# A change to a kernel

A Trainium2 kernel in Tile for eight cores. Each change is traced through the code before it is run; then its result is given, and at the end why.

## The inputs

From the reference program:

~~~python
kernel_name = 'mk_prb_d1_jaxref_r8_6e9a6e'
~~~

The reference program's inputs, by name, type and shape, before any split over the cores:

~~~text
L0_attn_x: bfloat16 [16, 256, 256]
L0_attn_wq: bfloat16 [256, 256]
L0_attn_wk: bfloat16 [256, 256]
L0_attn_wv: bfloat16 [256, 256]
L0_attn_wo: bfloat16 [256, 256]
L0_attn_fq1_w: bfloat16 [16, 16]
L0_attn_fq1_b: bfloat16 [16]
L0_attn_fq2_w: bfloat16 [16, 16]
L0_attn_fq2_b: bfloat16 [16]
L0_attn_fk1_w: bfloat16 [16, 16]
L0_attn_fk1_b: bfloat16 [16]
L0_attn_fk2_w: bfloat16 [16, 16]
L0_attn_fk2_b: bfloat16 [16]
L0_attn_norm_w: bfloat16 [16]
L0_ffn_router_w: bfloat16 [8, 256]
L0_ffn_gate_w: bfloat16 [8, 512, 256]
L0_ffn_up_w: bfloat16 [8, 512, 256]
L0_ffn_down_w: bfloat16 [8, 256, 512]
~~~

## The kernel

This version passes the check below.

~~~python
from contextlib import ExitStack
from concourse import mybir
from concourse.kernels.custom_comms.operand import get_peer_info
from concourse.libnrt import PhysicalAddress
from concourse.replica_groups import logical_to_physical_core_id
BF = mybir.dt.bfloat16
F32 = mybir.dt.float32
ALU = mybir.AluOpType
ACTF = mybir.ActivationFunctionType
AX = mybir.AxisListType
ENG = mybir.EngineType
ALL = ("core_a", "core_b", "hbm")
GROUPS = [list(range(8))]
CAP = 128
WIN = 76
def input_shard_spec():
    return {
        "L0_attn_x": (ALL, None, None),
        "L0_ffn_gate_w": (ALL, None, None),
        "L0_ffn_up_w": (ALL, None, None),
        "L0_ffn_down_w": (ALL, None, None),
    }
def kernel(tc, ins, outs):
    nc = tc.nc
    V, S, G, T = nc.vector, nc.scalar, nc.gpsimd, nc.tensor
    x, out = ins["L0_attn_x"], outs[0]
    with tc.sbuf_pool(name="cst", bufs=1) as cp, tc.sbuf_pool(name="rot", bufs=2) as rp, tc.psum_pool(
        name="ps", bufs=4
    ) as pp, ExitStack() as es:
        order = es.enter_context(ExitStack())
        order.enter_context(tc.manual_schedule(engines={ENG.PE, ENG.DVE, ENG.Activation, ENG.Pool, ENG.SP}))
        def mm(shape, dt=F32):
            return pp.tile(shape, dt, name="mm", tag="mm", bufs=7)
        def sb(name, shape, dt=BF):
            return cp.tile(shape, dt, name=name)
        gw = sb("gw", [128, 4, 256])
        uw = sb("uw", [128, 4, 256])
        dw = sb("dw", [128, 2, 512])
        xs = sb("xs", [128, 4, 256])
        wn = sb("wn", [128, 4, 2, 256])
        fw = sb("fw", [16, 4, 16])
        fb = sb("fb", [16, 5])
        rw = sb("rw", [8, 256])
        nc.sync.dma_start(
            out=xs[:].rearrange("p (b s) d -> p b s d", b=2), in_=x[:, :, :].rearrange("b (s p) d -> p b s d", p=128)
        )
        S.dma_start(out=uw[:], in_=ins["L0_ffn_up_w"][0].rearrange("(a p) h -> p a h", p=128))
        nc.sync.dma_start(out=gw[:], in_=ins["L0_ffn_gate_w"][0].rearrange("(a p) h -> p a h", p=128))
        nc.sync.dma_start(out=rw[:], in_=ins["L0_ffn_router_w"][:, :])
        for i, n in enumerate(["fq1", "fq2", "fk1", "fk2"]):
            nc.sync.dma_start(out=fw[:, i, :], in_=ins[f"L0_attn_{n}_w"][:, :])
        for i, n in ((2, "wv"), (1, "wk"), (0, "wq"), (3, "wo")):
            (nc.sync if i == 3 else S).dma_start(
                out=wn[:, i], in_=ins[f"L0_attn_{n}"][:, :].rearrange("(a p) d -> p a d", p=128)
            )
        oall = [sb(f"oall{i}", [128, 8, 256]) for i in range(8)]
        ones = sb("ones", [128, 128])
        ident = sb("ident", [128, 128])
        rep = sb("rep", [16, 128])
        bd = sb("bd", [128, 128])
        bdq = sb("bdq", [128, 128])
        cmask = sb("cmask", [128, 64])
        upper = sb("upper", [128, 128])
        em4 = sb("em4", [128, 4], F32)
        emask = sb("emask", [128, 2], F32)
        lmask = sb("lmask", [128, 8, 8])
        mhalf = sb("mhalf", [128, 32], F32)
        slot = sb("slot", [128, CAP, 8])
        pslot = sb("pslot", [CAP, 1], F32)
        nupper = sb("nupper", [128, 128])
        last = sb("last", [1, 8])
        hot = sb("hot", [128, 4, CAP, 8])
        V.memset(ones[:], 1.0)
        V.memset(mhalf[:], -0.5)
        V.memset(em4[:], 1.0)
        V.memset(last[:], CAP - 1.0)
        V.memset(lmask[:], 1.0)
        for t in (2, 3):
            V.memset(oall[t][:], 0.0)
        def asel(o, i, pat, op, base, cm):
            G.affine_select(out=o, in_=i, pattern=pat, compare_op=op, fill=0.0, base=base, channel_multiplier=cm)
        asel(ident[:], ones[:], [[1, 128]], ALU.is_equal, 0, -1)
        G.dma_start(out=dw[:], in_=ins["L0_ffn_down_w"][0].rearrange("(a p) h -> p a h", p=128))
        for i, n in enumerate(["fq1_b", "fq2_b", "fk1_b", "fk2_b", "norm_w"]):
            G.dma_start(out=fb[:, i : i + 1], in_=ins[f"L0_attn_{n}"][:].unsqueeze(1))
        asel(rep[:], ones[0:16, :], [[0, 8], [1, 16]], ALU.is_equal, 0, -1)
        asel(bd[:], ones[:], [[-16, 8], [0, 16]], ALU.is_ge, 0, 1)
        asel(bd[:], bd[:], [[16, 8], [0, 16]], ALU.is_ge, 15, -1)
        def late_constants():
            asel(lmask[:], lmask[:], [[1, 8], [-1, 8]], ALU.is_gt, 0, 0)
            G.iota(slot[:], pattern=[[1, CAP], [0, 8]], base=1, channel_multiplier=0, allow_small_or_imprecise_dtypes=True)
            asel(upper[:], ones[:], [[1, 128]], ALU.is_gt, 0, -1)
            G.tensor_scalar_mul(nupper[:], upper[:], -1.0)
            for a in range(2):
                G.memset(vb[a * 64 : a * 64 + 64, :, :, 1 - a, :], 0.0)
            for t in range(2):
                G.memset(hot[:, t:4:2, slice(0, CAP - WIN) if t else slice(WIN, CAP)], 0.0)
            asel(em4[:], em4[:], [[-32, 4]], ALU.is_ge, 0, 1)
            asel(em4[:], em4[:], [[32, 4]], ALU.is_ge, 15, -1)
            G.iota(pslot[:], pattern=[[0, 1]], base=1, channel_multiplier=1, allow_small_or_imprecise_dtypes=True)
            for a in range(2):
                asel(cmask[a * 64 : a * 64 + 64, :], ones[a * 64 : a * 64 + 64, 0:64], [[1, 64]], ALU.is_ge, 0, -1)
        gum = sb("gum", [128, 4, 512])
        dm = sb("dm", [128, 4, 256])
        gua = sb("gua", [128, 8, 4, 512])
        da = sb("da", [128, 8, 4, 256])
        osb = sb("osb", [128, 4, 256])
        most = sb("most", [16, 1], F32)
        mosts = sb("mosts", [16, 8, 1], F32)
        def busy(n):
            ps = mm([128, 128])
            for _ in range(n):
                T.matmul(ps[:], lhsT=ones[:], rhs=ones[:], start=True, stop=True)
        st = sb("st", [128, 4, 6], F32)
        mv = sb("mv", [128, 4, 2], F32)
        rs = sb("rs", [128, 4], F32)
        nm = sb("nm", [128, 4], F32)
        nr = sb("nr", [128, 4], F32)
        xn = sb("xn", [128, 4, 256])
        xT = sb("xT", [128, 2, 512])
        xnT = sb("xnT", [128, 2, 512])
        rwT = sb("rwT", [128, 2, 8])
        nmsw = sb("nmsw", [128, 4, 8], F32)
        lg = sb("lg", [128, 4, 8], F32)
        pr = sb("pr", [128, 4, 8], F32)
        wk = sb("wk", [128, 4, 8], F32)
        wkb = sb("wkb", [128, 4, 8])
        keep = sb("keep", [128, 4, 8])
        slots = sb("slots", [128, 4, 8])
        mx = sb("mx", [128, 4], F32)
        sm = sb("sm", [128, 4], F32)
        gt = sb("gt", [128, 4, 8, 8])
        eq = sb("eq", [128, 4, 8, 8])
        ahead = sb("ahead", [128, 4, 8, 8], F32)
        def transposed(dst, src, eng):
            for k in range(2):
                ps = mm([128, 512], BF)
                for t in range(4):
                    T.transpose(ps[:, t * 128 : t * 128 + 128], src[:, t, k * 128 : k * 128 + 128], ident[:])
                eng[k](dst[:, k, :], ps[:])
        busy(22)
        for t in range(4):
            V.bn_stats(st[:, t, :], xs[:, t, :])
        for t in range(4):
            V.bn_aggr(mv[:, t, :], st[:, t, :])
        V.tensor_scalar_add(rs[:], mv[:, :, 1], 1e-5)
        G.tensor_tensor(out=rs[:], in0=rs[:], in1=mhalf[:, 0:4], op=ALU.pow)
        V.tensor_scalar_mul(nm[:], mv[:, :, 0], -1.0)
        transposed(xT, xs, (S.copy, V.tensor_copy))
        for w, src in enumerate((gw, uw)):
            for k in range(2):
                ps = mm([128, 512], BF)
                for a in range(4):
                    T.transpose(ps[:, a * 128 : a * 128 + 128], src[:, a, k * 128 : k * 128 + 128], ident[:])
                (V.tensor_copy if k else S.copy)(gum[:, w * 2 + k, :], ps[:])
        for c in range(2):
            ps = mm([128, 2, 256], BF)
            for a in range(2):
                for k in range(2):
                    T.transpose(
                        ps[:, a, k * 128 : k * 128 + 128],
                        dw[:, k, (2 * c + a) * 128 : (2 * c + a) * 128 + 128],
                        ident[:],
                    )
            (V.tensor_copy if c else S.copy)(dm[:, 2 * c : 2 * c + 2, :], ps[:])
        cc = es.enter_context(
            tc.collective(
                replica_groups=GROUPS, shared_outs=[gua[:], da[:], mosts[:]] + [o[:] for o in oall], sems=11
            )
        )
        def gather(dst, src, sem):
            i = cc.remote_dma_broadcast_einops(dst, src, remote_sem=sem, repeat="R p f -> S p R f")
            cc.wait_inc(sem, i, acquire=[dst])
        gather(gua[:].rearrange("p r a f -> p r (a f)"), gum[:].rearrange("p a f -> p (a f)"), cc.sems[0])
        gather(da[:].rearrange("p r a f -> p r (a f)"), dm[:].rearrange("p a f -> p (a f)"), cc.sems[1])
        ps = mm([128, 2, 8], BF)
        for k in range(2):
            T.transpose(ps[:, k, :], rw[:, k * 128 : k * 128 + 128], ident[0:8, 0:8])
        V.tensor_copy(rwT[:], ps[:])
        busy(6)
        V.tensor_tensor(out=nr[:], in0=nm[:], in1=rs[:], op=ALU.mult)
        psw = mm([128, 8])
        for k in range(2):
            T.matmul(psw[:], lhsT=ones[:], rhs=rwT[:, k], start=k == 0, stop=k == 1)
        psl = mm([128, 4, 8])
        for t in range(4):
            for k in range(2):
                T.matmul(psl[:, t], lhsT=xT[:, k, t * 128 : t * 128 + 128], rhs=rwT[:, k], start=k == 0, stop=k == 1)
        def wide(a):
            return a.unsqueeze(2).broadcast_to([128, 4, 8])
        def center():
            V.tensor_tensor(
                out=nmsw[:], in0=wide(nm[:]), in1=psw[:].unsqueeze(1).broadcast_to([128, 4, 8]), op=ALU.mult
            )
            V.tensor_tensor(out=lg[:], in0=psl[:], in1=nmsw[:], op=ALU.add)
        def choose(b):
            ts = slice(2 * b, 2 * b + 2)
            p, g, q = pr[:, ts], gt[:, ts], eq[:, ts]
            pj = p.unsqueeze(2).broadcast_to([128, 2, 8, 8])
            pe = p.unsqueeze(3).broadcast_to([128, 2, 8, 8])
            lm = lmask[:].unsqueeze(1).broadcast_to([128, 2, 8, 8])
            return [
                lambda: V.tensor_tensor(out=q, in0=pj, in1=pe, op=ALU.is_equal),
                lambda: V.tensor_tensor(out=g, in0=pj, in1=pe, op=ALU.is_gt),
                lambda: V.tensor_tensor(out=q, in0=q, in1=lm, op=ALU.mult),
                lambda: V.tensor_tensor(out=g, in0=g, in1=q, op=ALU.add),
                lambda: V.tensor_tensor(out=ahead[:, ts], in0=g, in1=pj, op=ALU.mult),
                lambda: V.tensor_reduce(out=wk[:, ts], in_=ahead[:, ts], axis=AX.X, op=ALU.add),
                lambda: V.tensor_single_scalar(keep[:, ts], wk[:, ts], 0.9, op=ALU.is_le),
                lambda: enlist(b),
                lambda: V.tensor_tensor(out=wkb[:, ts], in0=keep[:, ts], in1=p, op=ALU.mult),
            ]
        def enlist(b):
            ps = mm([128, 2, 8])
            T.matmul(ps[:, 0], lhsT=upper[:], rhs=keep[:, 2 * b], start=True, stop=True)
            T.matmul(ps[:, 1], lhsT=nupper[:], rhs=keep[:, 2 * b + 1], start=True, stop=False)
            T.matmul(ps[:, 1], lhsT=ones[0:1, :], rhs=last[:], start=False, stop=True)
            ts = slice(2 * b, 2 * b + 2)
            V.scalar_tensor_tensor(slots[:, ts], ps[:], 1.0, keep[:, ts], op0=ALU.add, op1=ALU.mult)
        slotT = sb("slotT", [16, 2, 128])
        rows = [nc.dram_tensor(f"slot_rows{b}", [16, 128], BF) for b in range(2)]
        every = sb("every", [CAP, 2, 16, 128])
        def tell(b):
            ps = mm([16, 128], BF)
            T.transpose(ps[:], slots[:, 2 * b : 2 * b + 2].rearrange("p t e -> p (t e)"), ident[:])
            V.tensor_copy(slotT[:, b], ps[:])
            nc.sync.dma_start(out=rows[b][:, :], in_=slotT[:, b])
            nc.sync.dma_start(out=every[:, b], in_=rows[b][:, :].unsqueeze(0).broadcast_to([CAP, 16, 128]))
        chain = iter(
            [
                center,
                lambda: V.tensor_tensor(out=lg[:], in0=lg[:], in1=wide(rs[:]), op=ALU.mult),
                lambda: V.tensor_reduce(out=mx[:], in_=lg[:], axis=AX.X, op=ALU.max),
                lambda: V.tensor_tensor(out=lg[:], in0=lg[:], in1=wide(mx[:]), op=ALU.subtract),
                lambda: S.activation(pr[:], lg[:], ACTF.Exp),
                lambda: V.tensor_reduce(out=sm[:], in_=pr[:], axis=AX.X, op=ALU.add),
                lambda: V.reciprocal(sm[:], sm[:]),
                lambda: V.tensor_tensor(out=pr[:], in0=pr[:], in1=wide(sm[:]), op=ALU.mult),
                *choose(0),
                *choose(1),
            ]
        )
        def router(n):
            for _ in range(n):
                next(chain)()
        frep = sb("frep", [16, 4, 8, 16])
        fbd = sb("fbd", [128, 4, 128])
        bias = sb("bias", [128, 5], F32)
        wt = sb("wt", [128, 5, 2, 256])
        wot = sb("wot", [128, 2, 256])
        q = sb("q", [128, 2, 512])
        kk = sb("kk", [128, 2, 512])
        qeo = sb("qeo", [128, 2, 2, 512])
        kt = sb("kt", [128, 4, 256])
        def fold(i, copy=S.copy):
            wi, f = ((0, 0), (0, 1), (1, 2), (1, 3), (2, None))[i]
            ps = mm([128, 2, 256])
            for k in range(2):
                for g in range(2):
                    T.matmul(
                        ps[:, k, g * 128 : g * 128 + 128],
                        lhsT=wn[:, wi, g, k * 128 : k * 128 + 128],
                        rhs=ident[:] if f is None else fbd[:, f],
                        start=True,
                        stop=True,
                    )
            copy(wt[:, i], ps[:])
        def project(dst, b, g):
            pa, pb = mm([128, 512]), mm([128, 512])
            for pt, i in ((pa, b), (pb, b + 1)):
                for k in range(2):
                    T.matmul(
                        pt[:],
                        lhsT=wt[:, i, k, g * 128 : g * 128 + 128],
                        rhs=xnT[:, k, :],
                        start=k == 0,
                        stop=k == 1,
                    )
            t1 = rp.tile([128, 512], BF, name="t1")
            S.activation(t1[:], pa[:], ACTF.Identity, bias=bias[:, b : b + 1])
            V.scalar_tensor_tensor(dst[:, g], pb[:], bias[:, b + 1 : b + 2], t1[:], op0=ALU.add, op1=ALU.mult)
        def values(t):
            ps = mm([128, 16, 16])
            for k in range(2):
                T.matmul(ps[:], lhsT=xnT[:, k, t * 128 : t * 128 + 128], rhs=wt[:, 4, k], start=k == 0, stop=k == 1)
            S.copy(vb[0:64, t, :, 0, :], ps[0:64])
            S.copy(vb[64:128, t, :, 1, :], ps[64:128])
        over = sb("over", [1, 1], mybir.dt.int32)
        def longest():
            ps = mm([16, 4, 8])
            for t in range(4):
                T.matmul(ps[:, t], lhsT=ones[:, 0:16], rhs=keep[:, t], start=True, stop=True)
            cnt = sb("cnt", [16, 4, 8], F32)
            pair = sb("pair", [16, 2, 8], F32)
            one_, two_ = sb("one_", [16, 1], F32), sb("two_", [16, 1], F32)
            V.tensor_copy(cnt[:], ps[:])
            V.tensor_tensor(out=pair[:], in0=cnt[:, 0:4:2], in1=cnt[:, 1:4:2], op=ALU.add)
            V.tensor_reduce(out=one_[:], in_=cnt[:], axis=AX.XY, op=ALU.max)
            V.tensor_reduce(out=two_[:], in_=pair[:], axis=AX.XY, op=ALU.max)
            V.scalar_tensor_tensor(most[:], one_[:], float(CAP - WIN), two_[:], op0=ALU.add, op1=ALU.max)
            gather(mosts[:], most[:], cc.sems[10])
        def overflow():
            V.tensor_reduce(out=over[:], in_=mosts[0:1], axis=AX.XY, op=ALU.max)
        spread = sb("spread", [CAP, 4, 8, 128])
        xe = sb("xe", [128, 2, 8, 2, CAP])
        ws = sb("ws", [CAP, 2, 8], F32)
        def window(t):
            return slice(CAP - WIN, CAP) if t % 2 else slice(0, WIN)
        def mark(t):
            w = window(t)
            V.tensor_tensor(
                out=hot[:, t, w],
                in0=slot[:, w],
                in1=slots[:, t].unsqueeze(1).broadcast_to([128, WIN, 8]),
                op=ALU.is_equal,
            )
        def route_x(b, e0):
            ps = mm([128, 2, 2, CAP])
            for e in range(2):
                for k in range(2):
                    for t in range(2):
                        w = window(t)
                        T.matmul(
                            ps[:, e, k, w],
                            lhsT=xn[:, 2 * b + t, k * 128 : k * 128 + 128],
                            rhs=hot[:, 2 * b + t, w, e0 + e],
                            start=e == 0 and k == 0 and t == 0,
                            stop=t == 1,
                            skip_group_check=True,
                        )
            (V.tensor_copy if e0 % 4 else S.copy)(xe[:, b, e0 : e0 + 2], ps[:])
        def route_w(b):
            ps = mm([CAP, 8])
            for e in range(8):
                for t in range(2):
                    T.matmul(
                        ps[:, e : e + 1],
                        lhsT=hot[:, 2 * b + t, :, e],
                        rhs=wkb[:, 2 * b + t, e : e + 1],
                        start=t == 0,
                        stop=t == 1,
                    )
            V.tensor_copy(ws[:, b], ps[:])
        def route_y(b):
            V.tensor_scalar(
                spread[:, 2 * b : 2 * b + 2].rearrange("p t e c -> p (t e) c"),
                every[:, b],
                pslot[:],
                None,
                op0=ALU.is_equal,
            )
        oT = sb("oT", [128, 2, 512])
        kvs = sb("kvs", [128, 2, 2, 3, 128])
        sT = sb("sT", [128, 2, 4, 2, 2, 2, 64])
        def states(b):
            for g in range(2):
                ps = mm([128, 3, 8, 16])
                for j in range(3):
                    for i in range(j + 1):
                        t, a = 2 * b + i // 2, i % 2
                        T.matmul(
                            ps[:, j],
                            lhsT=kt[:, t, g * 128 : g * 128 + 128],
                            rhs=vb[:, t, g * 8 : g * 8 + 8, a, :],
                            start=i == 0,
                            stop=i == j,
                        )
                V.tensor_tensor(
                    out=kvs[:, b, g],
                    in0=ps[:].rearrange("p j h e -> p j (h e)"),
                    in1=bd[:].unsqueeze(1).broadcast_to([128, 3, 128]),
                    op=ALU.mult,
                )
        def scores(b, half):
            pss = {r: mm([128, 2, 2, 2, 64]) for r in (2 * half, 2 * half + 1)}
            for tt in range(2):
                for g in range(2):
                    for a in range(2):
                        c0 = (2 * b + tt) * 128 + a * 64
                        for r in pss:
                            T.matmul(
                                pss[r][a * 64 : a * 64 + 64, tt, g],
                                lhsT=kk[r * 32 : r * 32 + 32, g, c0 : c0 + 64],
                                rhs=qeo[r * 32 : r * 32 + 32, g, :, c0 : c0 + 64],
                                start=True,
                                stop=True,
                            )
            for r in pss:
                V.tensor_tensor(
                    out=sT[:, b, r].rearrange("p a b c f -> p (a b c) f"),
                    in0=pss[r][:].rearrange("p a b c f -> p (a b c) f"),
                    in1=cmask[:].unsqueeze(1).broadcast_to([128, 8, 64]),
                    op=ALU.mult,
                )
        def heads(b):
            po = mm([128, 2, 16, 16])
            for tt in range(2):
                rows = po[tt * 64 : tt * 64 + 64]
                t = 2 * b + tt
                first = True
                for a in range(2):
                    j = 2 * tt + a
                    if j == 0:
                        continue
                    for g in range(2):
                        c0 = t * 128 + a * 64
                        T.matmul(
                            rows[:, a, g * 8 : g * 8 + 8],
                            lhsT=q[:, g, c0 : c0 + 64],
                            rhs=kvs[:, b, g, j - 1],
                            start=first,
                            stop=False,
                            skip_group_check=True,
                        )
                        first = False
                for h in range(16):
                    p, par = h // 2, h % 2
                    T.matmul(
                        rows[:, :, h, :],
                        lhsT=sT[:, b, p % 4, tt, p // 4, par, :],
                        rhs=vb[:, t, h],
                        start=False,
                        stop=h == 15,
                        skip_group_check=True,
                    )
            sq = rp.tile([128, 32, 16], F32, name="sq")
            ob = rp.tile([128, 32, 16], F32, name="ob")
            ms = rp.tile([128, 32], F32, name="ms")
            on = rp.tile([128, 2, 256], BF, name="on")
            pv = po[:].rearrange("p a h e -> p (a h) e")
            S.activation(sq[:], pv, ACTF.Square, scale=0.25)
            S.copy(ob[:], pv)
            V.tensor_reduce(out=ms[:], in_=sq[:], axis=AX.X, op=ALU.add)
            V.tensor_scalar_add(ms[:], ms[:], 1e-5)
            G.tensor_tensor(out=ms[:], in0=ms[:], in1=mhalf[:], op=ALU.pow)
            G.tensor_tensor(
                out=on[:].rearrange("p a (h e) -> p (a h) e", e=16),
                in0=ob[:],
                in1=ms[:].unsqueeze(2).broadcast_to([128, 32, 16]),
                op=ALU.mult,
            )
            return on
        def turn(b, on):
            ps = mm([128, 2, 2, 128], BF)
            for k in range(2):
                for a in range(2):
                    T.transpose(ps[:, k, a], on[:, a, k * 128 : k * 128 + 128], ident[:])
            for k in range(2):
                dst = oT[:, k, b * 256 : b * 256 + 256].rearrange("p (t a c) -> p a t c", t=2, a=2)
                V.tensor_copy(dst, ps[:, k].rearrange("p a (t c) -> p a t c", t=2))
        def hidden(e, xin):
            pg, pu = mm([128, 4, CAP]), mm([128, 4, CAP])
            for pt, o in ((pg, 0), (pu, 2)):
                for i in range(4):
                    for k in range(2):
                        T.matmul(
                            pt[:, i],
                            lhsT=gua[:, e, o + k, i * 128 : i * 128 + 128],
                            rhs=xin[:, k],
                            start=k == 0,
                            stop=k == 1,
                        )
            sg = rp.tile([128, 4, CAP], BF, name="sg")
            h = rp.tile([128, 4, CAP], BF, name="h", bufs=5)
            S.activation(sg[:], pg[:], ACTF.Silu)
            V.tensor_tensor(out=h[:], in0=pu[:], in1=sg[:], op=ALU.mult)
            return h
        def down(b, e, h):
            py = mm([CAP, 256])
            for i in range(4):
                T.matmul(py[:], lhsT=h[:, i], rhs=da[:, e, i], start=i == 0, stop=i == 3)
            y = rp.tile([CAP, 256], BF, name="y", bufs=5)
            S.activation(y[:], py[:], ACTF.Copy, scale=ws[:, b, e : e + 1])
            return y
        def scatter(b, e, y, acc):
            for t in range(2):
                T.matmul(
                    acc[:, t],
                    lhsT=spread[:, 2 * b + t, e],
                    rhs=y[:],
                    start=e == 0 and t == 0,
                    stop=e == 7,
                    skip_group_check=True,
                )
        def experts(b, after=()):
            acc = pp.tile([128, 2, 256], F32, name="acc", tag="acc", bufs=1)
            hs, ys = {}, {}
            back, lag = (3, 5) if b == 0 else (1, 2)
            for i in range(8 + lag):
                if i < 8:
                    hs[i] = hidden(i, xe[:, b, i])
                if 0 <= i - back < 8:
                    ys[i - back] = down(b, i - back, hs[i - back])
                if 0 <= i - lag:
                    scatter(b, i - lag, ys[i - lag], acc)
                for at, fn in after:
                    if at == i:
                        fn(acc)
            return acc
        def silu_table():
            one = sb("one", [1, 1], F32)
            S.activation(one[:], ones[0:1, 0:1], ACTF.Silu)
        def center_x(t):
            if t in (1, 2):
                S.activation(xn[:, t], xs[:, t], ACTF.Identity, bias=nr[:, t : t + 1], scale=rs[:, t : t + 1])
            else:
                G.tensor_scalar(xn[:, t], xs[:, t], nm[:, t : t + 1], rs[:, t : t + 1], op0=ALU.add, op1=ALU.mult)
        def queries(g):
            project(q, 0, g)
        def split_queries(g):
            for par in range(2):
                G.tensor_scalar_mul(qeo[:, g, par], q[:, g], emask[:, par : par + 1])
        def keys(t, copy):
            ps = mm([128, 2, 256], BF)
            for d in range(2):
                for g in range(2):
                    c0 = (t + d) * 128
                    T.transpose(ps[:, d, g * 128 : g * 128 + 128], kk[:, g, c0 : c0 + 128], ident[:])
            copy(kt[:, t : t + 2], ps[:])
        vb = sb("vb", [128, 4, 16, 2, 16])
        for t in (3, 2, 1, 0):
            center_x(t)
        S.copy(frep[:], fw[:].unsqueeze(2).broadcast_to([16, 4, 8, 16]))
        G.tensor_scalar_mul(bdq[:], bd[:], 0.25)
        late_constants()
        busy(4)
        router(1)
        router(3)
        psf = mm([128, 4, 128])
        for i in range(4):
            T.matmul(psf[:, i], lhsT=frep[:, i].rearrange("p a b -> p (a b)"), rhs=rep[:], start=True, stop=True)
        psb = mm([128, 5])
        T.matmul(psb[:], lhsT=rep[:], rhs=fb[:], start=True, stop=True)
        router(1)
        silu_table()
        transposed(xnT, xn, (V.tensor_copy, V.tensor_copy))
        V.tensor_tensor(
            out=fbd[:, 1:4], in0=psf[:, 1:4], in1=bd[:].unsqueeze(1).broadcast_to([128, 3, 128]), op=ALU.mult
        )
        router(1)
        V.tensor_copy(bias[:], psb[:])
        router(1)
        V.tensor_tensor(out=fbd[:, 0], in0=psf[:, 0], in1=bdq[:], op=ALU.mult)
        router(1)
        V.tensor_scalar_mul(bias[:, 0:1], bias[:, 0:1], 0.25)
        busy(6)
        fold(2)
        fold(3, V.tensor_copy)
        fold(4)
        fold(0)
        fold(1)
        router(5)
        project(kk, 2, 0)
        router(1)
        values(0)
        router(1)
        values(1)
        project(kk, 2, 1)
        router(1)
        mark(0)
        router(1)
        mark(1)
        queries(0)
        tell(0)
        values(2)
        values(3)
        queries(1)
        keys(0, S.copy)
        V.tensor_reduce(out=emask[:, 0:1], in_=em4[:], axis=AX.X, op=ALU.add)
        V.tensor_scalar(emask[:, 1:2], emask[:, 0:1], -1.0, 1.0, op0=ALU.mult, op1=ALU.add)
        split_queries(0)
        split_queries(1)
        for e in range(0, 8, 2):
            route_x(0, e)
        route_w(0)
        keys(2, V.tensor_copy)
        def weights_o():
            ps = mm([128, 2, 256], BF)
            for k in range(2):
                for o in range(2):
                    T.transpose(ps[:, k, o * 128 : o * 128 + 128], wn[:, 3, o, k * 128 : k * 128 + 128], ident[:])
            S.activation(wot[:], ps[:], ACTF.Copy, scale=bias[:, 4:5])
        on = {}
        def attend(b):
            on[b] = heads(b)
        ov = out[:, :, :].rearrange("(r b) (s p) d -> p b r s d", r=8, p=128)
        def project_out(b, acc, first):
            for t in range(2):
                for k in range(2):
                    T.matmul(
                        acc[:, t],
                        lhsT=oT[:, k, (2 * b + t) * 128 : (2 * b + t) * 128 + 128],
                        rhs=wot[:, k],
                        start=first and k == 0 and t == 0,
                        stop=False,
                        skip_group_check=True,
                    )
                T.matmul(
                    acc[:, t], lhsT=ident[:], rhs=xs[:, 2 * b + t], start=False, stop=first, skip_group_check=True
                )
        part = sb("part", [128, 2, 256], F32)
        def finish_first():
            ps = mm([128, 2, 256])
            project_out(0, ps, True)
            V.tensor_tensor(out=osb[:, 0:2], in0=ps[:], in1=part[:], op=ALU.add)
            for t in range(2):
                send(t, t)
        def store(t, o):
            for r in range(2):
                nc.sync.dma_start(
                    out=ov[:, t // 2, 4 * r : 4 * r + 4, t % 2], in_=oall[o][:, 4 * r : 4 * r + 4]
                )
        def send(t, o):
            gather(oall[o][:], osb[:, t], cc.sems[2 + o])
            store(t, o)
        def send_to_first(ts):
            def route(arm, r):
                node = arm.node_id_4
                at = arm.logical - arm.logical % 8
                src = PhysicalAddress.from_phys(logical_to_physical_core_id(at + r, node), node_id=node)
                dst = PhysicalAddress.from_phys(logical_to_physical_core_id(at, node), node_id=node)
                return get_peer_info(src, dst)
            for arm in tc.SwitchCoreId([ENG.Pool]):
                me = arm.logical % 8
                peer = route(arm, me)
                for t in ts:
                    cc.remote_dma(
                        oall[t][:, me],
                        osb[:, t],
                        remote_sem=cc.sems[2 + t],
                        pid=peer.peer_pid,
                        routing_id=peer.peer_routing_id,
                        dma_engine_mask=peer.peer_dma_mask,
                    )
                if me == 0:
                    for t in ts:
                        n = sum(route(arm, r).peer_dma_mask.bit_count() for r in range(8))
                        cc.wait_inc(cc.sems[2 + t], n, acquire=[oall[t][:]])
            for t in ts:
                store(t, t)
        acc = experts(
            0,
            (
                (0, lambda _: states(0)),
                (0, lambda _: router(3)),
                (1, lambda _: scores(0, 0)),
                (1, lambda _: router(4)),
                (2, lambda _: router(1)),
                (2, lambda _: scores(0, 1)),
                (3, lambda _: router(1)),
                (3, lambda _: route_y(0)),
                (3, lambda _: attend(0)),
                (3, lambda _: tell(1)),
                (4, lambda _: mark(2)),
                (4, lambda _: states(1)),
                (5, lambda _: mark(3)),
                (6, lambda _: route_x(1, 0)),
                (6, lambda _: scores(1, 0)),
                (7, lambda _: route_x(1, 2)),
                (8, lambda _: scores(1, 1)),
                (8, lambda _: route_w(1)),
                (9, lambda _: attend(1)),
                (9, lambda _: route_x(1, 4)),
            ),
        )
        S.copy(part[:], acc[:])
        acc = experts(
            1,
            (
                (0, lambda _: route_x(1, 6)),
                (0, lambda _: weights_o()),
                (1, lambda _: route_y(1)),
                (2, lambda _: turn(0, on[0])),
                (2, lambda _: longest()),
                (3, lambda _: finish_first()),
                (4, lambda _: turn(1, on[1])),
                (5, lambda acc: project_out(1, acc, False)),
                (6, lambda _: overflow()),
            ),
        )
        V.tensor_copy(osb[:, 2], acc[:, 0])
        S.copy(osb[:, 3], acc[:, 1])
        rv = nc.values_load(over[:], min_val=0, max_val=256, skip_runtime_bounds_check_because="a list counts 256 tokens")
        order.close()
        send_to_first((2, 3))
        with tc.If(rv > CAP):
            wkf = sb("wkf", [128, 4, 8], F32)
            total = sb("total", [128, 2, 256], F32)
            V.tensor_tensor(out=wkf[:], in0=keep[:], in1=pr[:], op=ALU.mult)
            for b in range(2):
                for t in range(2):
                    at = 2 * b + t
                    for e in range(8):
                        h = hidden(e, xnT[:, :, at * 128 : at * 128 + 128])
                        py = mm([128, 256])
                        for i in range(4):
                            T.matmul(py[:], lhsT=h[:, i], rhs=da[:, e, i], start=i == 0, stop=i == 3)
                        w = wkf[:, at, e : e + 1]
                        if e:
                            V.scalar_tensor_tensor(total[:, t], py[:], w, total[:, t], op0=ALU.mult, op1=ALU.add)
                        else:
                            V.tensor_scalar(total[:, t], py[:], w, None, op0=ALU.mult)
                ps = mm([128, 2, 256])
                project_out(b, ps, True)
                V.tensor_tensor(out=osb[:, 2 * b : 2 * b + 2], in0=ps[:], in1=total[:], op=ALU.add)
            for t in range(4):
                send(t, 4 + t)
~~~

## The check

Each version is built for the chip and then run in the instruction-level simulator with its race detector on. The run must end, and the outputs must be finite and agree with the reference within bounds. A version can fail by a data race, a semaphore race, a deadlock, NaN or inf, wrong values, a read of memory that it has not written, or a refusal by the build. The simulator fills memory that was never written with NaN and refuses most reads of bytes that still belong to an earlier tile. Tile gives a tile its slot at its first write; tiles of one tag take their slots in the order in which the code first writes them, while other ready work may be reordered; a deadlock over slots is found when the kernel is built.

## Change 1, to the kernel above

~~~diff
--- before.py
+++ after.py
@@ -1,3 +1,4 @@
+import math
 from contextlib import ExitStack
 from concourse import mybir
 from concourse.kernels.custom_comms.operand import get_peer_info
@@ -65,6 +66,9 @@
         emask = sb("emask", [128, 2], F32)
         lmask = sb("lmask", [128, 8, 8])
         mhalf = sb("mhalf", [128, 32], F32)
+        euler = sb("euler", [128, 4, 8], F32)
+        vb = sb("vb", [128, 4, 16, 2, 16])
+        one = sb("one", [1, 1], F32)
         slot = sb("slot", [128, CAP, 8])
         pslot = sb("pslot", [CAP, 1], F32)
         nupper = sb("nupper", [128, 128])
@@ -72,6 +76,14 @@
         hot = sb("hot", [128, 4, CAP, 8])
         V.memset(ones[:], 1.0)
         V.memset(mhalf[:], -0.5)
+        V.memset(euler[:], math.e)
+        S.activation(one[:], ones[0:1, 0:1], ACTF.Silu)
+        S.activation(
+            vb[:].rearrange("p t h a e -> p (t h a e)").rearrange("p (c d) -> p c d", d=128),
+            ones[:].unsqueeze(1).broadcast_to([128, 16, 128]),
+            ACTF.Copy,
+            scale=0.0,
+        )
         V.memset(em4[:], 1.0)
         V.memset(last[:], CAP - 1.0)
         V.memset(lmask[:], 1.0)
@@ -87,12 +99,9 @@
         asel(bd[:], ones[:], [[-16, 8], [0, 16]], ALU.is_ge, 0, 1)
         asel(bd[:], bd[:], [[16, 8], [0, 16]], ALU.is_ge, 15, -1)
         def late_constants():
-            asel(lmask[:], lmask[:], [[1, 8], [-1, 8]], ALU.is_gt, 0, 0)
             G.iota(slot[:], pattern=[[1, CAP], [0, 8]], base=1, channel_multiplier=0, allow_small_or_imprecise_dtypes=True)
             asel(upper[:], ones[:], [[1, 128]], ALU.is_gt, 0, -1)
             G.tensor_scalar_mul(nupper[:], upper[:], -1.0)
-            for a in range(2):
-                G.memset(vb[a * 64 : a * 64 + 64, :, :, 1 - a, :], 0.0)
             for t in range(2):
                 G.memset(hot[:, t:4:2, slice(0, CAP - WIN) if t else slice(WIN, CAP)], 0.0)
             asel(em4[:], em4[:], [[-32, 4]], ALU.is_ge, 0, 1)
@@ -163,6 +172,8 @@
                         ident[:],
                     )
             (V.tensor_copy if c else S.copy)(dm[:, 2 * c : 2 * c + 2, :], ps[:])
+        G.tensor_scalar_mul(bdq[:], bd[:], 0.25)
+        asel(lmask[:], lmask[:], [[1, 8], [-1, 8]], ALU.is_gt, 0, 0)
         cc = es.enter_context(
             tc.collective(
                 replica_groups=GROUPS, shared_outs=[gua[:], da[:], mosts[:]] + [o[:] for o in oall], sems=11
@@ -232,7 +243,7 @@
                 lambda: V.tensor_tensor(out=lg[:], in0=lg[:], in1=wide(rs[:]), op=ALU.mult),
                 lambda: V.tensor_reduce(out=mx[:], in_=lg[:], axis=AX.X, op=ALU.max),
                 lambda: V.tensor_tensor(out=lg[:], in0=lg[:], in1=wide(mx[:]), op=ALU.subtract),
-                lambda: S.activation(pr[:], lg[:], ACTF.Exp),
+                lambda: G.tensor_tensor(out=pr[:], in0=euler[:], in1=lg[:], op=ALU.pow),
                 lambda: V.tensor_reduce(out=sm[:], in_=pr[:], axis=AX.X, op=ALU.add),
                 lambda: V.reciprocal(sm[:], sm[:]),
                 lambda: V.tensor_tensor(out=pr[:], in0=pr[:], in1=wide(sm[:]), op=ALU.mult),
@@ -423,7 +434,7 @@
                         stop=h == 15,
                         skip_group_check=True,
                     )
-            sq = rp.tile([128, 32, 16], F32, name="sq")
+            sq = rp.tile([128, 32, 16], F32, name="sq", bufs=1)
             ob = rp.tile([128, 32, 16], F32, name="ob")
             ms = rp.tile([128, 32], F32, name="ms")
             on = rp.tile([128, 2, 256], BF, name="on")
@@ -497,9 +508,6 @@
                     if at == i:
                         fn(acc)
             return acc
-        def silu_table():
-            one = sb("one", [1, 1], F32)
-            S.activation(one[:], ones[0:1, 0:1], ACTF.Silu)
         def center_x(t):
             if t in (1, 2):
                 S.activation(xn[:, t], xs[:, t], ACTF.Identity, bias=nr[:, t : t + 1], scale=rs[:, t : t + 1])
@@ -509,7 +517,7 @@
             project(q, 0, g)
         def split_queries(g):
             for par in range(2):
-                G.tensor_scalar_mul(qeo[:, g, par], q[:, g], emask[:, par : par + 1])
+                (G if par else V).tensor_scalar_mul(qeo[:, g, par], q[:, g], emask[:, par : par + 1])
         def keys(t, copy):
             ps = mm([128, 2, 256], BF)
             for d in range(2):
@@ -517,14 +525,11 @@
                     c0 = (t + d) * 128
                     T.transpose(ps[:, d, g * 128 : g * 128 + 128], kk[:, g, c0 : c0 + 128], ident[:])
             copy(kt[:, t : t + 2], ps[:])
-        vb = sb("vb", [128, 4, 16, 2, 16])
         for t in (3, 2, 1, 0):
             center_x(t)
-        S.copy(frep[:], fw[:].unsqueeze(2).broadcast_to([16, 4, 8, 16]))
-        G.tensor_scalar_mul(bdq[:], bd[:], 0.25)
-        late_constants()
-        busy(4)
+        fold(4)
         router(1)
+        V.tensor_copy(frep[:], fw[:].unsqueeze(2).broadcast_to([16, 4, 8, 16]))
         router(3)
         psf = mm([128, 4, 128])
         for i in range(4):
@@ -532,47 +537,46 @@
         psb = mm([128, 5])
         T.matmul(psb[:], lhsT=rep[:], rhs=fb[:], start=True, stop=True)
         router(1)
-        silu_table()
-        transposed(xnT, xn, (V.tensor_copy, V.tensor_copy))
+        late_constants()
         V.tensor_tensor(
             out=fbd[:, 1:4], in0=psf[:, 1:4], in1=bd[:].unsqueeze(1).broadcast_to([128, 3, 128]), op=ALU.mult
         )
+        V.tensor_tensor(out=fbd[:, 0], in0=psf[:, 0], in1=bdq[:], op=ALU.mult)
+        transposed(xnT, xn, (V.tensor_copy, V.tensor_copy))
+        busy(4)
+        fold(2)
+        fold(3)
         router(1)
         V.tensor_copy(bias[:], psb[:])
         router(1)
-        V.tensor_tensor(out=fbd[:, 0], in0=psf[:, 0], in1=bdq[:], op=ALU.mult)
+        V.tensor_scalar_mul(bias[:, 0:1], bias[:, 0:1], 0.25)
         router(1)
-        V.tensor_scalar_mul(bias[:, 0:1], bias[:, 0:1], 0.25)
-        busy(6)
-        fold(2)
-        fold(3, V.tensor_copy)
-        fold(4)
         fold(0)
         fold(1)
-        router(5)
+        values(0)
+        values(1)
+        router(2)
         project(kk, 2, 0)
+        router(4)
+        project(kk, 2, 1)
+        values(2)
+        values(3)
         router(1)
-        values(0)
-        router(1)
-        values(1)
-        project(kk, 2, 1)
+        queries(0)
         router(1)
         mark(0)
         router(1)
         mark(1)
-        queries(0)
+        queries(1)
         tell(0)
-        values(2)
-        values(3)
-        queries(1)
-        keys(0, S.copy)
         V.tensor_reduce(out=emask[:, 0:1], in_=em4[:], axis=AX.X, op=ALU.add)
         V.tensor_scalar(emask[:, 1:2], emask[:, 0:1], -1.0, 1.0, op0=ALU.mult, op1=ALU.add)
         split_queries(0)
-        split_queries(1)
+        keys(0, S.copy)
         for e in range(0, 8, 2):
             route_x(0, e)
         route_w(0)
+        split_queries(1)
         keys(2, V.tensor_copy)
         def weights_o():
             ps = mm([128, 2, 256], BF)
~~~

### Trace

1. Hunks in order.
   - `import math` is added.
   - Tiles `euler` [128,4,8] F32, `vb` and `one` are declared early. New: `V.memset(euler[:], math.e)`, the `Silu` warm-up on `one`, and a ScalarE `Copy` with `scale=0.0` over all of `vb`.
   - `late_constants` loses the `lmask` select and the two `vb` memsets. `bdq` and `lmask` are now written by GpSimd before `tc.collective`.
   - `Exp` becomes a GpSimd `pow`.
   - `sq` gets `bufs=1`; `silu_table` and the later `vb` declaration go.
   - `split_queries` uses VectorE for `par` 0.
   - `frep` is copied by VectorE. `fold`, `values`, `project`, `late_constants`, `busy`, `keys`, `transposed` and the `router` counts are reordered. One `busy` call is dropped.

2. Zeroing of `vb`. The tile holds 4·16·2·16 = 2048 elements per partition. The flattened output view is [128,16,128], also 2048, and the input is `ones` broadcast to [128,16,128]. Its dtype is bf16, all in SBUF. `ones` is written by the first `V.memset`, above the activation. The result is 1·0 = 0, finite. Later `S.copy(vb[0:64, t, :, 0, :], ...)` and `S.copy(vb[64:128, t, :, 1, :], ...)` fill only the matching blocks. The blocks [0:64, index 1] and [64:128, index 0] stay zero, exactly those the removed `G.memset` wrote with `1 - a`. All three writes are tracked by Tile, so their order follows from its dependencies rather than from queue order.

3. The `pow`. Is it legal on GpSimd, and is it exp? The operands `euler`, `lg` and `pr` are all F32 SBUF tiles of [128,4,8]; no PSUM operand appears, which GpSimd could not touch. `rs` is already computed by `in0=rs, in1=mhalf, op=ALU.pow`, where the exponent is `in1`, so the new form gives e^lg. The base is positive. `lg` has had the row maximum subtracted, so it is at most 0: the largest value is 1, no overflow occurs, and the sum is at least about 1. A token lying very near the 0.9 threshold could flip, but that exposure is tiny.

4. Router count. The chain holds 8 + 9 + 9 = 26 entries. New calls before `experts`: 1, 3, 1, 1, 1, 1, 2, 4, 1, 1, 1 = 17. `experts(0)` takes 3+4+1+1 = 9, total 26. By index: `center` is 0; entries 1–3 follow; `pow` is 4; sum 5, reciprocal 6, normalise 7. `router(2)` runs 8–9, `router(4)` runs 10–13, then 14 is `keep`, 15 is `enlist(0)` and 16 is `wkb`. `mark(0)` and `mark(1)` come after 15, so `slots[:, 0:2]` exists. `route_w(0)` comes after 16. The third lambda of `choose` (entry 10) reads `lmask`, whose select now runs far earlier, after `V.memset(lmask[:], 1.0)`.

5. Constants moved later. `late_constants` now follows entry 4. Its products are first read thus: `upper` and `nupper` at entry 15; `slot` and the zeroed parts of `hot` at `mark(0)` and `route_x`; `em4` at `emask`; `pslot` at `route_y`; `cmask` at `scores`. All stand below it in the code. `bdq` is written after both `bd` selects and read by `fbd[:, 0]` later.

6. Folds. `fold(4)` uses `ident` and `wn[:, 2]`, which is loaded at the top, so it needs no `fbd`. `frep` is copied by VectorE before the `psf` matmuls that read it. `fbd[:, 1:4]` and `fbd[:, 0]` are written before `fold(2)`, `fold(3)`, `fold(0)` and `fold(1)`. `fold(2)` takes column 2, `fold(3)` column 3, and `fold(0)` and `fold(1)` columns 0 and 1. `bias` is copied and column 0 scaled before `project(kk, 2, 0)` and `queries(0)`. `transposed(xnT, ...)` precedes both `values` and `project`.

7. PSUM slots. `mm` has 7 slots and `acc` one: eight banks, unchanged. Could a manually ordered engine wait for a slot whose reader lies later? After `busy(6)` the first writes run `psw`, `psl`, `fold(4)`, `psf`, `psb`, two `transposed` tiles, `busy(4)`, `fold(2)`, `fold(3)`.
   - `psw` and `psl` are read by `center`, before `psf` is written.
   - `psf` is read by both `fbd` lines, before `transposed`.
   - `psb` is the one held longest: two transposes, one busy tile and two folds make five tiles before `V.tensor_copy(bias[:], psb[:])`. That is six live at most, under seven, and the next (`fold(0)`) follows the read in code.
   - Afterwards each helper evacuates its own `mm` tiles before returning, so no `mm` wait points at a later instruction.

8. Cross-engine order. `pow` on GpSimd waits on VectorE's subtract, and VectorE's sum waits on `pow`; both follow code order. The GpSimd items just ahead of it are `center_x(3)` and `center_x(0)`, which need only `xs`, `nm` and `rs`, and, before them, the two gathers, which sit at the same point on every core. The moved `bdq` and `lmask` lines stand before `tc.collective` and wait only on local writes. No semaphore index or `wait_inc` changes.

9. `sq` with one buffer. `heads(1)` writes `sq` only after `V.tensor_reduce(out=ms[:], in_=sq[:], ...)` of `heads(0)`, which stands earlier. Tile supplies the release wait. Space: `sq` drops by 32·16·4 = 2048 bytes per partition and `euler` adds 128; `vb` and `one` merely move. The total shrinks.

10. `split_queries`. VectorE writes `qeo[:, g, 0]` and GpSimd `qeo[:, g, 1]`, disjoint bytes. `emask` is an F32 [128,1] pointer scalar, written by VectorE just above. The Trainium skill's VectorE page warns that a same-engine read after write needs a semaphore; Tile adds it from the tracked accesses. `split_queries(1)` follows `queries(1)` and precedes `scores(0, 0)`. `keys(0, S.copy)` reads `kk[:, :, 0:256]`, already projected for both `g`, and `keys(2, ...)` precedes `states(1)`.

11. Weighing. No moved read precedes its writer, the router count matches, PSUM slots never wait on later work and SBUF use falls. The riskiest new access is `G.tensor_tensor(out=pr[:], in0=euler[:], in1=lg[:], op=ALU.pow)`, closed by the `V.memset(euler[:], math.e)` line and the identical operand form used for `rs`. What remains is a small numeric risk at the 0.9 threshold. The forecast is that the version passes.

Verdict before the run: it passes the check (chance of passing: 88 in 100).

### Result

The version passed the check.

## Why change 1 passed

A near version read memory that it had not written, or went out of bounds:

~~~text
concourse.bass_interp.WorkerFailure: Worker process crashed during simulation: 1 (exit code 1), 2 (exit code 1), 3 (exit code 1), 4 (exit code 1), 5 (exit code 1), 6 (exit code 1), 7 (exit code 1), 8 (exit code 1)
Worker 1 raised RuntimeError: Attempt to read data for sbuf tensor slots_194 (id: 63) accessed memory that's uninitialized
(The other workers' errors are in this exception's `raised`, and on stderr.)
~~~

From that version to this one:

~~~diff
--- before.py
+++ after.py
@@ -558,5 +558,5 @@
         router(2)
         project(kk, 2, 0)
-        router(3)
+        router(4)
         project(kk, 2, 1)
         values(2)
~~~

The easiest place to break is the hand-counted feed of `chain`. `enlist(0)`, the only writer of `slots[:, 0:2]`, is the sixteenth of its 26 entries, and `mark(0)` reads `slots[:, 0]`.

The calls before `mark(0)` are now 1, 3, 1, 1, 1, 1, 2, 4, 1 and 1, which make 16. `enlist(0)` is therefore traced immediately before `mark(0)`. The line that keeps this right is `router(4)` between the two `project(kk, 2, ...)` calls.

The near version differs only by `router(3)` there. Fifteen entries then run, the last being the `keep` comparison, and `mark(0)` is traced ahead of the first write of `slots`. That fits the message "sbuf tensor slots_194 ... memory that's uninitialized", which is printed for worker 1; all eight workers crashed. The message names the tensor but not the reading instruction; by code order `mark(0)` is the only reader of `slots` that stands ahead of its writer in the near version.

The rule comes from the message and the stated check: a version can fail by a read of memory that it has not written, as the near version does at `slots`. Code order decides it, because Tile builds dependencies from the accesses already traced and cannot wait for a write traced later.

The trace in hindsight. The forecast was right. Step 4 decided it: its 17 entries drawn before `experts`, 9 inside and 26 in all recount correctly, as do its entry numbers, and its words "`mark(0)` and `mark(1)` come after 15" give the order that the near version loses. Step 5 is wrong on one reader: `mark(0)` does not read `hot`, and `route_x` reads it only inside `window(t)`, which the zeroed parts lie outside, so their first reader is `route_w(0)`. That call also stands below `late_constants()`, so the conclusion of step 5 holds. The pass settles, for the check's inputs, the doubt of step 3 about values near the 0.9 threshold and that of step 7 about slots. Step 11 ranked the `pow` as riskiest; the near run shows the router count to be at least as fragile, a point that step 4 had already closed. Behaviour on a chip: not run.

To carry over. When a change regroups calls that draw from one iterator of closures, number the entries and check that the entry which first writes a buffer is drawn before each reader in code order, since one draw fewer can leave the read ahead of its write.
